# A change to a kernel

A Trainium2 kernel in raw Bass. Each change is traced through the code before it is run; then its result is given, and at the end why.

## The inputs

From the reference program:

~~~python
kernel_name = 'mk_early_fusion_d1_tok_img512_r4_7e329e'
~~~

The reference program's inputs, by name, type and shape:

~~~text
x: float32 [8, 1, 128, 128]
txt: float32 [8, 128, 128]
L0_tok_W1_w: float32 [128, 256]
L0_tok_W1_b: float32 [128]
L0_tok_W1_sw: float32 [128, 256]
L0_tok_W1_sb: float32 [128]
L0_tok_W2_w: float32 [128, 256]
L0_tok_W2_b: float32 [128]
L0_tok_W2_sw: float32 [128, 256]
L0_tok_W2_sb: float32 [128]
L0_tok_W3_w: float32 [128, 128]
L0_tok_W3_b: float32 [128]
L0_tok_eps_in1: float32 [256]
L0_tok_eps_out1: float32 [128]
L0_tok_eps_in2: float32 [256]
L0_tok_eps_out2: float32 [128]
L0_attn_Wq: float32 [128, 256]
L0_attn_bq: float32 [256]
L0_attn_Wk: float32 [128, 256]
L0_attn_bk: float32 [256]
L0_attn_Wv: float32 [128, 128]
L0_attn_bv: float32 [128]
L0_ffn_gate_w: float32 [8, 128]
L0_ffn_w1: float32 [8, 512, 128]
L0_ffn_w2: float32 [8, 128, 512]
L0_ffn_w3: float32 [8, 512, 128]
L0_ffn_sw1: float32 [512, 128]
L0_ffn_sw2: float32 [128, 512]
~~~

## The kernel

This version passes the check below. Parts that the changes do not touch are left out, as marked.

~~~python
import math
import numpy as np
import concourse.bass as bass
from concourse import mybir
from contextlib import ExitStack
B, IMG_SIDE, PATCH = 8, 128, 16
SIDE = IMG_SIDE // PATCH
N_IMG, N_TXT = SIDE * SIDE, 128
SEQ = N_IMG + N_TXT
D = 128
T = B * SEQ // 128
PAIRS = B // 2
TJ = 3
PT = TJ * 128
HEADS, DH = 8, 16
HS = 2 * HEADS
HSC = 8
LAM = 0.5
KC = PATCH * PATCH // 128
E, I = 8, 512
IC = I // 128
SLOT_TILES = (B * SEQ + E * 127) // 128
EPS = 1e-5
NPART = 3
Q_PARTS = (0, 1, 2, 0, 1, 0)
K_PARTS = (2, 1, 0, 1, 0, 0)
Q_COPIES = ((48, 0, 32), (80, 0, 16))
K_COPIES = ((48, 16, 32), (80, 32, 16))
SROWS = 16 * len(K_PARTS)
SHALF = SEQ - 128
W_COLS = dict(wq=2 * D, wk=2 * D, wv=D, w3=D, sw1=I, sw2=IC * D, gate=E)
C_COLS = dict(ident=128, ones=128, tri=128, pe=128, tile_no=SLOT_TILES, prio=E, token=T)
XW = D + 1
HB = XW + D
NSEP = 4
# ... lines 36 to 42 stand in the diff
def columns(cols):
    at, out = 0, {}
    for name, n in cols.items():
        out[name] = slice(at, at + n)
        at += n
    return out, at
def build_kernel(nc, xT, txt, wn, npack, rows, wpack, cpack, w13, w2, out):
# ... lines 50 to 55 left out
    hx_dram = nc.dram_tensor("hx_scratch", [B * SEQ + 1, XW], F32, kind="Internal").ap()
    hb_dram = nc.dram_tensor("hb_scratch", [B * SEQ + 1, HB], F32, kind="Internal").ap()
    ctx = ExitStack()
    with ctx:
        def sb(name, shape, dt=F32):
            return ctx.enter_context(nc.sbuf_tensor(name, shape, dt))
        def sem(name):
            return ctx.enter_context(nc.semaphore(name))
        bank = [ctx.enter_context(nc.psum_tensor(f"bank{i}", [128, 512], F32)) for i in range(8)]
        NST = 3
        SF = HS * PT // 2
# ... lines 67 to 74 left out
        x_sb = free_k[:, 0:1024].rearrange("p (c t) -> p c t", c=KC)
        wn_sb = free_k[:, 1024:2048].rearrange("p (m c n) -> p m c n", m=4, c=KC)
        np_sb = sb("np_sb", [128, NN])
        rows_sb = sb("rows_sb", [128, 2, 128])
# ... lines 79 to 82 left out
        def C(name):
            return c_sb[:, CC[name]]
# ... lines 85 to 87 left out
        noise = sb("noise", [128, 6])
# ... lines 89 to 92 left out
        wt = free_k[:, 2048:2304].rearrange("p (c n) -> p c n", c=KC)
        w1n = free_k[:, 2304:2560].rearrange("p (c n) -> p c n", c=KC)
        w2n = free_k[:, 2560:2816].rearrange("p (c n) -> p c n", c=KC)
        bn_ = sb("bn_", [128, 2])
        bq4 = sb("bq4", [128, 2])
        peb = sb("peb", [128, 128])
        g_sb = free_q[:, 0:512]
        inner = free_q[:, 512:1024]
        gm = free_q[:, 1024:1536]
        ex = free_q[:, 1536:2048]
        mu = free_q[:, 2048:2560]
        mr = free_q[:, 2560:3072]
# ... lines 105 to 107 left out
        stats = sb("stats", [128, T, 6])
        mv = sb("mv", [128, T, 2])
        ve = sb("ve", [128, T])
        rstd = sb("rstd", [128, T])
        ln_u = sb("ln_u", [128, T])
        ln_b = sb("ln_b", [128, T])
        NF = 4
        NW = 3
        f_ring = sb("f_ring", [128, NF, PT])
        r1, r1v = sb("r1", [128, PT]), sb("r1v", [128, PT])
        parts = sb("parts", [128, NF, NPART, PT], BF16)
# ... lines 119 to 121 left out
        q_st, k_st = [[stacks[:, (2 * i + m) * 2 * SF:(2 * i + m + 1) * 2 * SF].rearrange("p (g t) -> p g t", g=HS) for i in range(NST)] for m in range(2)]
# ... lines 123 to 127 left out
        GH = TJ * HEADS // 2
# ... lines 129 to 162 left out
        def carve(where, *shape):
            space, at = spaces[where]
            n = math.prod(shape)
            spaces[where][1] += n
            v = space[:, at:at + n]
# ... lines 168 to 173 left out
        xsT = carve("exp", NXT, D)
        sA = carve("exp", 2, I)
        gT = carve("exp", 2, I)
        NY = 4
        y_sb = carve("exp", NY, D)
        AHEAD = 7
        assert spaces["stack"][1] <= 2 * SF and spaces["exp"][1] <= 2 * GH * 2 * SEQ
        ld_x, ld_wn, ld_rows, ld_wp, ld_c, ld_id, ld_np = [sem(f"ld_{n}") for n in ("x", "wn", "rows", "wp", "c", "id", "np")]
        ld_txt = [sem("ld_txt0"), sem("ld_txt1")]
        cast_done = sem("cast_done")
        wq_done = sem("wq_done")
        hi0_done, r1_done, mid0_done, mid1_done = [sem(n) for n in ("hi0_done", "r1_done", "mid0_done", "mid1_done")]
        w_ld, w_cp = sem("w_ld"), sem("w_cp")
        dve_step, pool_step = sem("dve_step"), sem("pool_step")
# ... lines 188 to 194 stand in the diff
        hn_ready, hn_act = sem("hn_ready"), sem("hn_act")
        lnb_done = sem("lnb_done")
        tr_done = sem("tr_done")
        hnT_done = sem("hnT_done")
        bq_done = sem("bq_done")
# ... lines 200 to 210 stand in the diff
        s_ready, s_max = sem("s_ready"), sem("s_max")
        mx_evac, mx_split = sem("mx_evac"), sem("mx_split")
        st_ready, exp_done = sem("st_ready"), sem("exp_done")
        av_done, av_free = sem("av_done"), [sem("av_free0"), sem("av_free1")]
# ... lines 215 to 228 left out
        STACK_DMAS = len(Q_COPIES) + len(K_COPIES)
# ... lines 230 to 243 left out
        misc_no = {item: n for n, item in enumerate(misc_order)}
# ... lines 245 to 259 left out
                return hnT_done, copies(PAIRS + n)
            return (mx_evac, 2 * p + n + 1) if kind == "max" else (out_read, TJ * p + n + 1)
        ORDER = (0, 2, 1)
        def batches(j):
# ... lines 264 to 269 stand in the diff
            h_txt = h[:, :, :].rearrange("p (a j) d -> p a j d", j=TJ)
            txt_v = txt.rearrange("(a j) n d -> n a j d", j=2)
            sp.dma_start(np_sb[:, :], npack).then_inc(ld_np, 16)
            sp.dma_start(c_sb[:, 0:256], cpack[:, 0:256]).then_inc(ld_id, 16)
# ... lines 274 to 279 stand in the diff
            for j in range(2):
                sp.dma_start(h_txt[:, 1:PAIRS, 2 * j, :], txt_v[:, 1:PAIRS, j, :]).then_inc(ld_txt[1], 16)
            def ones_rows(b):
                v = k_st[b][SROWS:SROWS + NPART, :, :].rearrange("p g t -> p (g t)").rearrange("p (a c) -> p a c", c=128)
# ... lines 284 to 305 stand in the diff
                b = p % NST
                sp.wait_ge(part_ld[b][ch], 16 * 2 * NPART * (p // NST + 1))
# ... lines 308 to 328 stand in the diff
            def load_max(p, ch):
                sp.wait_ge(mx_evac, 2 * p + ch + 1)
                if p >= NST:
                    sp.wait_ge(st_ready, TJ * HEADS * (p - NST + 1))
                sp.dma_start(q_st[p % NST][SROWS:SROWS + NPART, HSC * ch:HSC * (ch + 1), :].rearrange("p g t -> p (g t)"), mx_p[:, ch, :])\
                    .then_inc(max_ld[p % NST][ch], 16)
            for ch in range(2):
                gather_parts(1, ch)
                copy_blocks(1, ch)
            for p in range(2, PAIRS):
                load_max(p - 2, 1)
                gather_parts(p, 0)
                copy_blocks(p, 0)
                load_max(p - 1, 0)
                gather_parts(p, 1)
                copy_blocks(p, 1)
# ... lines 345 to 348 left out
            for e, at in enumerate((0, 3, 11, 14, 17, 23)):
# ... lines 350 to 353 left out
                sp.wait_ge(st_ready, TJ * HEADS * 2 + at)
# ... lines 355 to 361 left out
            hx_v = hx_dram[1:B * SEQ + 1, :].rearrange("(t p) x -> p t x", p=128)
            hb_v = hb_dram[1:B * SEQ + 1, :].rearrange("(t p) x -> p t x", p=128)
# ... lines 364 to 375 left out
        def _(pool):
            steps = [0]
            def link(ins):
                steps[0] += 1
                ins.then_inc(pool_step, 1)
                pool.wait_ge(pool_step, steps[0])
# ... lines 382 to 387 left out
            def split(r):
                pool.wait_ge(f_done, r - 3)
                pool.wait_ge(part_ld[(r // 4 - 1) % NST][r % 4 // 2], 16 * 2 * NPART * ((r // 4 - 1) // NST + 1))
                f, pr = f_ring[:, r % NF, :], parts[:, r % NF, :, :]
# ... lines 392 to 398 stand in the diff
            for dst, name in ((ident_b, "ident"), (ones_b, "ones"), (tri_b, "tri")):
                if name == "tri":
                    pool.wait_ge(ld_c, 16)
# ... lines 402 to 413 stand in the diff
            link(pool.tensor_scalar(hnj[0:N_IMG, :, 1, D], hnj[0:N_IMG, :, 1, D], 1.0, -float(N_TXT), ALU.mult, ALU.add))
            link(pool.tensor_scalar(vals[:, :, 1], C("token"), C("token")[:, 0:1], None, ALU.subtract))
            link(pool.tensor_tensor(vals[:, :, 0], C("token"), vals[:, :, 1], ALU.subtract))
            pool.tensor_scalar(vals[:, :, 0], vals[:, :, 0], 1.0, 1.0, ALU.mult, ALU.add).then_inc(ids_done, 1)
            for r in (2, 3):
                f, pr = f_ring[:, r, :], parts[:, r, :, :]
                pool.wait_ge(r1_done, r + 1)
                pool.tensor_scalar(pr[:, 1, :], f, 1.0, 0.0, ALU.mult, ALU.add).then_inc(mid1_done, 1)
# ... lines 422 to 431 stand in the diff
            for t in range(T):
                pool.wait_ge(lane_done, 1 if t < T_EARLY else 2)
                pool.tensor_scalar(lanes[:, t, :], lane_no[:, :], lane_f[:, t:t + 1], None, ALU.is_equal).then_inc(lanes_pool, 1)
            def gather(dst, src, t, done):
                pool.indirect_dma_start(out=dst, out_offset=None, in_=src, in_offset=bass.IndirectOffsetOnAxis(ap=id_u[:, t:t + 1], axis=0),
                                        bounds_check=B * SEQ, oob_is_err=False).then_inc(done, 16)
# ... lines 438 to 448 left out
            for t in range(SLOT_TILES):
                pool.wait_ge(out_id, t + 1)
                pool.wait_ge(y_cp, t + 1)
                pool.indirect_dma_start(out=out, out_offset=bass.IndirectOffsetOnAxis(ap=out_u[:, t:t + 1], axis=0), in_=y_sb[:, t % NY, :], in_offset=None,
                                        bounds_check=B * SEQ - 1, oob_is_err=False).then_inc(stored[t % NY], 16)
                if t + AHEAD < SLOT_TILES:
                    gather_rows(t + AHEAD)
            for i in range(NY):
# ... lines 457 to 471 stand in the diff
                    act.activation(hn[:, t, 0:D], h[:, t, :], ACT.Identity, bias=ln_b[:, t:t + 1], scale=rstd[:, t:t + 1]).then_inc(hn_act, 1)
            def copy_hnT(n):
                if n >= PAIRS:
                    act.wait_ge(misc_ready, misc_no[("hnT", 0, n - PAIRS)] + 1)
                else:
                    act.wait_ge(tr_done, copies(n))
                c = PT * (n % PAIRS)
                src = mbank(("hnT", 0, n - PAIRS)) if n >= PAIRS else bank[(5, 4)[n % 2]]
                act.activation(hnT[:, c:c + PT], src[:, 0:PT], ACT.Copy).then_inc(hnT_done, 1)
# ... lines 481 to 489 left out
            def hi0(n):
                act.wait_ge(misc0_ready, n + 1)
                act.activation(parts[:, n, 0, :], bank[PROJ0_BANKS[n]][:, 0:PT], ACT.Identity, bias=bias_of(n)).then_inc(hi0_done, 1)
            def mid0(n):
                act.wait_ge(r1_done, n + 1)
                act.activation(parts[:, n, 1, :], f_ring[:, n, :], ACT.Copy).then_inc(mid0_done, 1)
            def evac_proj(p, n):
# ... lines 497 to 499 left out
                act.wait_ge(split_done[r % NF], r // NF)
                act.activation(f_ring[:, r % NF, :], mbank(item)[:, 0:PT], ACT.Identity, bias=bias_of(n)).then_inc(f_done, 1)
            def evac_max(p, ch):
# ... lines 503 to 506 left out
                act.activation(mx_p[:, ch, :], mbank(item)[0:NPART * HSC, 0:PT], ACT.Copy).then_inc(mx_evac, 1)
# ... lines 508 to 510 left out
                act.dma_start(q_st[p % NST][SROWS:SROWS + NPART, HSC * ch:HSC * (ch + 1), :].rearrange("p g t -> p (g t)"), mx_p[:, ch, :])\
                    .then_inc(max_ld[p % NST][ch], 16)
            def exp(p, hd, i):
                g = TJ * (HEADS * p + hd) + i
                act.wait_ge(st_ready, g + 1)
                half = g // GH
                if half >= 2:
                    act.wait_ge(av_done, 3 * (half - 1))
                act.activation(p_ring[:, half % 2, TJ * (hd % 4) + ORDER[i], :, :], bank[2 + g % 2][:, 0:2 * SEQ].rearrange("p (s q) -> p s q", s=2),
                               ACT.Exp).then_inc(exp_done, 1)
# ... lines 521 to 526 left out
            exp_gate(0)
            act.wait_ge(ld_wp, 16)
            act.activation(wq_s[:, :], W("wq"), ACT.Copy, scale=DH ** -0.5).then_inc(wq_done, 1)
            exp_gate(1)
            copy_hnT0_txt()
            copy_hnT0_img()
            act.wait_ge(bq_done, 1)
            hi0(0)
            hi0(1)
            mid0(0)
# ... lines 537 to 544 stand in the diff
            normalise(LN_LAST, 2)
            copy_hnT(2)
            copy_hnT(3)
            for p in range(PAIRS):
                for hd in range(HEADS):
# ... lines 550 to 565 left out
                    if hd in TURN_HEADS and p == PAIRS - 1:
                        copy_hnT(PAIRS + TURN_HEADS.index(hd))
# ... lines 568 to 575 left out
            copy_hnT(PAIRS + 3)
# ... lines 577 to 598 left out
        def _(dve):
            steps = [0]
            def link(ins):
                steps[0] += 1
                ins.then_inc(dve_step, 1)
                dve.wait_ge(dve_step, steps[0])
            def step(ins):
                steps[0] += 1
                ins.then_inc(dve_step, 1)
                return steps[0]
            def rsqrt_steps(y, v, u):
                yield dve.tensor_scalar(y.bitcast(I32), v.bitcast(I32), -0.5, float(0x5F3759DF), ALU.mult, ALU.add)
                for _ in range(3):
                    yield dve.tensor_tensor(u, v, y, ALU.mult)
                    yield dve.scalar_tensor_tensor(u, u, -0.5, y, ALU.mult, ALU.mult)
                    yield dve.scalar_tensor_tensor(y, u, 1.5, y, ALU.add, ALU.mult)
            def rsqrt(y, v, u):
                for ins in rsqrt_steps(y, v, u):
                    link(ins)
            link(dve.memset(mv[:, :, :], 1.0))
            dve.wait_ge(ld_np, 16)
# ... lines 620 to 622 left out
            link(dve.tensor_tensor(noise[:, :], eps, nz_y[:, :], ALU.mult))
            dve.wait_ge(ld_id, 16)
            for m in range(2):
                dve.tensor_scalar(diag[:, m, :], ident, noise[:, 4 + m:5 + m], None, ALU.mult).then_inc(diag_done, 1)
            hj = h[:, :, :].rearrange("p (a j) d -> p a j d", j=TJ)
            def ln_stats(ts):
                for t in ts:
                    ins = dve.bn_stats(stats[:, t, :], h[:, t, :])
                link(ins)
                for t in ts:
                    ins = dve.bn_aggr(mv[:, t, :], stats[:, t, :])
                link(ins)
            def ln_rstd(sl):
                link(dve.tensor_scalar(ve[:, sl], mv[:, sl, 1], EPS, None, ALU.add))
                rsqrt(rstd[:, sl], ve[:, sl], ln_u[:, sl])
            def ln_bias(sl):
                dve.scalar_tensor_tensor(ln_b[:, sl], mv[:, sl, 0], -1.0, rstd[:, sl], ALU.mult, ALU.mult).then_inc(lnb_done, 1)
            def ln_apply(ts):
# ... lines 641 to 683 stand in the diff
                pb = peb[:, :].rearrange("p (a d) -> p a d", a=1).to_broadcast([128, n, D])
                src = bank[4] if i == 0 else bank[5]
                at = D * (i == 2)
                link(dve.tensor_tensor(hj[:, a0:a0 + n, 1, :], src[:, at:at + n * D].rearrange("p (a d) -> p a d", a=n), pb, ALU.add))
            def bias_of(n):
                return N("bk")[:, n // 2:n // 2 + 1] if n % 2 else bq4[:, n // 2:n // 2 + 1]
            def rest0(n):
                dve.wait_ge(hi0_done, n + 1)
                dve.scalar_tensor_tensor(f_ring[:, n, :], bank[PROJ0_BANKS[n]][:, 0:PT], bias_of(n), parts[:, n, 0, :], ALU.add, ALU.subtract)\
                    .then_inc(r1_done, 1)
            def low0(n):
                dve.wait_ge(mid0_done, n + 1)
                dve.wait_ge(r1_done, n + 1)
                dve.tensor_tensor(parts[:, n, 2, :], f_ring[:, n, :], parts[:, n, 1, :], ALU.subtract).then_inc(split_done[n], 1)
            def take_v(p):
                item = ("proj", p, 4)
                dve.wait_ge(misc_ready, misc_no[item] + 1)
                bv = rows_sb[:, 1:2, :].rearrange("p a (h d) -> p a h d", d=DH).to_broadcast([128, TJ, HEADS, DH])
                dve.tensor_tensor(vaug[:, TJ * p:TJ * (p + 1), :, 0:DH], mbank(item)[:, 0:PT].rearrange("p (j h d) -> p j h d", j=TJ, d=DH),
                                  bv, ALU.add).then_inc(v_done, 1)
# ... lines 704 to 711 left out
            def split_steps(p, ch):
                dve.wait_ge(s_max, TJ * HEADS * p + GH * (ch + 1))
# ... lines 714 to 720 left out
                dve.wait_ge(dve_step, n)
                n = step(dve.tensor_tensor(mx_r[:, :, :], src, mx_s[:, ch, :, 0, :], ALU.subtract))
                yield
                dve.wait_ge(dve_step, n)
                n = step(dve.tensor_copy(mx_s[:, ch, :, 1, :], mx_r[:, :, :]))
                yield
                dve.wait_ge(dve_step, n)
# ... lines 728 to 737 left out
            def join_steps(p):
# ... lines 739 to 742 left out
                yield link(dve.scalar_tensor_tensor(o2v, ov[:, :, 1, :], -LAM, ov[:, :, 0, :], ALU.mult, ALU.add))
                yield link(dve.tensor_tensor(hp, hp, o2v, ALU.add))
                yield ln_stats(range(TJ * p, TJ * (p + 1)))
            def out_join(p):
                for _ in join_steps(p):
                    pass
            def choose(i):
                dve.wait_ge(lg_mm, i + 1)
                sl = (slice(0, T_EARLY), slice(T_EARLY, T))[i]
                n = sl.stop - sl.start
                def wide(ap):
                    return ap.rearrange("p (t a) -> p t a", a=1).to_broadcast([128, n, E])
                lgv = bank[RANK_BANK][:, E * sl.start:E * sl.stop].rearrange("p (t e) -> p t e", e=E)
                prio = C("prio").rearrange("p (a e) -> p a e", a=1).to_broadcast([128, n, E])
                link(dve.tensor_reduce(mxl[:, sl], lgv, AX.X, ALU.max))
                link(dve.tensor_tensor(oh[:, sl, :], lgv, wide(mxl[:, sl]), ALU.is_ge))
                link(dve.tensor_tensor(oh[:, sl, :], oh[:, sl, :], prio, ALU.mult))
                link(dve.tensor_reduce(mxl[:, sl], oh[:, sl, :], AX.X, ALU.max))
                link(dve.tensor_tensor(oh[:, sl, :], oh[:, sl, :], wide(mxl[:, sl]), ALU.is_equal))
                dve.tensor_copy(oh_b[:, sl, :], oh[:, sl, :]).then_inc(oh_done, 1)
            def lane_of(i):
                dve.wait_ge(rank_mm, i + 1)
                sl = (slice(0, T_EARLY), slice(T_EARLY, T))[i]
                rankv = bank[RANK_BANK][:, 128 + E * sl.start:128 + E * sl.stop].rearrange("p (t e) -> p t e", e=E)
                link(dve.tensor_tensor(lg[:, sl, :], rankv, oh[:, sl, :], ALU.mult))
                link(dve.tensor_reduce(rk[:, sl], lg[:, sl, :], AX.X, ALU.add))
                link(dve.tensor_copy(rk_i[:, sl], rk[:, sl]))
                link(dve.tensor_scalar(rk_i[:, sl], rk_i[:, sl], 7, None, ALU.arith_shift_right))
                link(dve.tensor_copy(hi_f[:, sl], rk_i[:, sl]))
                dve.scalar_tensor_tensor(lane_f[:, sl], hi_f[:, sl], -128.0, rk[:, sl], ALU.mult, ALU.add).then_inc(lane_done, 1)
            def lane_numbers():
                dve.wait_ge(lane_mm, 1)
                dve.tensor_copy(lane_no[:, :], bank[RANK_BANK][:, 384:512]).then_inc(lane_no_done, 1)
# ... lines 776 to 815 stand in the diff
                for t in LN_LAST:
                    n = step(dve.bn_stats(stats[:, t, :], h[:, t, :]))
                yield
                dve.wait_ge(dve_step, n)
                for t in LN_LAST:
                    n = step(dve.bn_aggr(mv[:, t, :], stats[:, t, :]))
                yield
                dve.wait_ge(dve_step, n)
                n = step(dve.tensor_scalar(ve[:, sl], mv[:, sl, 1], EPS, None, ALU.add))
                yield
                dve.wait_ge(dve_step, n)
                for ins in rsqrt_steps(rstd[:, sl], ve[:, sl], ln_u[:, sl]):
                    n = step(ins)
                    yield
                    dve.wait_ge(dve_step, n)
                yield ln_bias(sl)
            splitting, last_norm = iter(()), last_norm_steps()
            for a in range(TJ * HEADS):
                if a == GH - 2:
# ... lines 835 to 841 stand in the diff
            for p in range(PAIRS):
                for hd in range(HEADS):
                    if p + 1 < PAIRS:
                        for i in range(TJ):
                            row_max(p + 1, hd, i)
                            for _ in range(1 + (i == 1)):
                                next(splitting, None)
                            if p == 2 and hd in (1, 2, 3) and i == 1:
                                next(joining)
                        if hd % 4 == 3:
                            splitting = split_steps(p + 1, hd // 4)
                    elif hd == 0:
                        for _ in splitting:
                            pass
# ... lines 856 to 892 left out
            dve.tensor_tensor(tile_v[:, :, :, :], tile_oh[:, :, :].rearrange("p t (a n) -> p t a n", a=1).to_broadcast([128, T, 2, SLOT_TILES]),
                              vals[:, :, :].rearrange("p t (v a) -> p t v a", a=1).to_broadcast([128, T, 2, SLOT_TILES]), ALU.mult).then_inc(tile_done, 1)
# ... lines 895 to 899 left out
            def add_shared(tc):
                dve.wait_ge(sh_y, tc + 1)
                hv4 = h[:, 4 * tc:4 * tc + 4, :].rearrange("p t d -> p (t d)")
                dve.tensor_tensor(hv4, bank[SY_BANKS[tc]][:, :], hv4, ALU.add).then_inc(sh_add, 1)
# ... lines 904 to 907 left out
            dve.tensor_tensor(id_u[:, :], inv[:, SLOT_TILES:2 * SLOT_TILES], id_lo[:, :], ALU.add).then_inc(id_done, 1)
# ... lines 909 to 917 left out
            def gate(t):
# ... lines 919 to 922 left out
                dve.tensor_tensor(gT[:, t % 2, :], bank[UP_BANKS[1][t % 2]][:, :], sA[:, t % 2, :], ALU.mult).then_inc(gated, 1)
            def add_base(t):
# ... lines 925 to 929 left out
                dve.tensor_tensor(y_sb[:, t % NY, :], bank[Y_BANKS[t % 2]][:, 0:D], (x_first if t < NSEP else xs)[:, t, XW:HB], ALU.add).then_inc(y_cp, 1)
# ... lines 931 to 942 left out
        def _(pe):
            pe.wait_ge(ld_id, 16)
            pe.wait_ge(diag_done, 2)
            for m in range(2):
# ... lines 947 to 958 stand in the diff
                pe.wait_ge(ld_wp, 16)
                for a in ((0,), (1,), range(2, PAIRS))[i]:
                    dst = bank[5][:, D * (a - 1):D * a] if i else bank[4][:, 0:D]
                    ins = pe.matmul(dst, g_sb[:, 128 * a:128 * (a + 1)], W("w3"), start=True, stop=True)
                ins.then_inc(h_mm, 1)
            def transposes(n):
# ... lines 965 to 967 left out
                elif n < PAIRS:
                    pe.wait_ge(hn_act, len(LN_TEXT) + n - 1)
# ... lines 970 to 989 left out
            def proj0(n, img):
                pe.wait_ge(hnT_done, 2 if img else 1)
                pe.wait_ge(wq_done, 1)
                if n >= 2:
                    pe.wait_ge(act_done, 1)
                tok = [bank[PROJ0_BANKS[n]][:, 0:PT].rearrange("p (j t) -> p j t", j=TJ), hnT[:, 0:PT].rearrange("p (j t) -> p j t", j=TJ)]
                dst, src = [v[:, 1, :] if img else v[:, 0:TJ:2, :] for v in tok]
                ins = pe.matmul(dst, weight_of(n), src, start=True, stop=True)
                if img:
                    ins.then_inc(misc0_ready, 1)
# ... lines 1000 to 1005 left out
            def proj(p, n):
                tok = slice(PT * p, PT * (p + 1))
# ... lines 1008 to 1015 left out
                ins.then_inc(misc_ready, 1)
            def score(p, hd, i):
                g = TJ * (HEADS * p + hd) + i
# ... lines 1019 to 1025 stand in the diff
                    pe.wait_ge(s_max, g - 1)
                for s in range(2):
                    for r0, rn, bb in batches(j):
                        ins = pe.matmul(bank[g % 2][r0:r0 + rn, SEQ * s:SEQ * (s + 1)],
                                        q_st[p % NST][0:SROWS, 2 * hd + s, 128 * j + r0:128 * j + r0 + rn],
                                        k_st[p % NST][0:SROWS, 2 * hd + s, SEQ * bb:SEQ * (bb + 1)], start=True, stop=True)
                ins.then_inc(s_ready, 1)
            def max_rows(p, ch):
# ... lines 1034 to 1037 left out
                for j in range(TJ):
                    ins = pe.matmul(mbank(item)[0:NPART * HSC, 128 * j:128 * (j + 1)], mx_s[:, ch, j, :, :].rearrange("p s g -> p (s g)"), ident_b[:, :],
                                    start=True, stop=True)
                ins.then_inc(misc_ready, 1)
            def score_t(p, hd, i):
                g = TJ * (HEADS * p + hd) + i
                j = ORDER[i]
                if g % GH == 0:
                    pe.wait_ge(max_ld[p % NST][hd // 4], 16 * (p // NST + 1))
                    pe.wait_ge(ones_done, 16 * NST)
                if g == 0:
                    pe.wait_ge(act_done, 3)
                if g >= 2:
                    pe.wait_ge(exp_done, g - 1)
                for s in range(2):
                    for r0, rn, bb in batches(j):
                        ins = pe.matmul(bank[2 + g % 2][r0:r0 + rn, SEQ * s:SEQ * (s + 1)],
                                        k_st[p % NST][0:SROWS + NPART, 2 * hd + s, 128 * j + r0:128 * j + r0 + rn],
                                        q_st[p % NST][0:SROWS + NPART, 2 * hd + s, SEQ * bb:SEQ * (bb + 1)], start=True, stop=True)
                ins.then_inc(st_ready, 1)
            def weigh(half, u):
                p, hg = divmod(half, 2)
                pe.wait_ge(exp_done, GH * (half + 1) - 2 + u)
# ... lines 1061 to 1105 left out
            def ranks(i):
# ... lines 1107 to 1110 left out
                last = c1 // E - 1
                for u in range(last + 1):
                    a = max(c0, E * u)
                    ins = pe.matmul(rank[:, a:c1], (ones_b if u else tri_b)[:, :], ohv[:, a - E * u:c1 - E * u], start=(u == 0), stop=(u == last))
# ... lines 1115 to 1124 left out
            def sh_out(tc, rows=range(4)):
# ... lines 1126 to 1128 left out
                elif tc == 1:
# ... lines 1130 to 1132 left out
                for i in rows:
# ... lines 1134 to 1136 left out
                if rows[-1] == 3:
                    ins.then_inc(sh_y, 1)
            gates(0, 0)
            gates(0, 1)
            gates(1, 0)
# ... lines 1142 to 1152 stand in the diff
            proj(1, 0)
            for g in range(TJ * HEADS):
                if g in (1, 3, 5, 8):
                    proj(1, (1, 3, 5, 8).index(g) + 1)
                if g == 4:
                    image_tokens(2)
                if g == GH + 5:
# ... lines 1160 to 1164 left out
            for p in range(PAIRS):
                for hd in range(HEADS):
# ... lines 1167 to 1186 left out
                    last = p == PAIRS - 1
# ... lines 1188 to 1261 left out
            for t in range(SLOT_TILES):
# ... lines 1263 to 1267 left out
                last = t + 1 == SLOT_TILES
# ... lines 1269 to 1278 left out
def layouts(inputs):
# ... lines 1280 to 1283 left out
    wn = np.stack([g("tok_" + n).T.reshape(KC, 128, 128).transpose(1, 0, 2) for n in ("W1_w", "W1_sw", "W2_w", "W2_sw")], axis=1)
# ... lines 1285 to 1291 left out
    rows = np.stack([g("tok_W3_b"), g("attn_bv")])[None]
# ... lines 1293 to 1319 left out
~~~

## The check

Each version is built for the chip and then run in the instruction-level simulator with its race detector on. The run must end, and the outputs must be finite and agree with the reference within bounds. A version can fail by a data race, a semaphore race, a deadlock, NaN or inf, wrong values, a read of memory that it has not written, or a refusal by the build. The simulator fills memory that was never written with NaN and refuses most reads of bytes that still belong to an earlier tile.

## Change 1, to the kernel above

~~~diff
--- before.py
+++ after.py
@@ -36,7 +36,6 @@
 T_EARLY = 6
 NO_TOKEN = 4096.0
 GROUPS = (slice(0, 2 * N_IMG), slice(2 * N_IMG, 4 * N_IMG), slice(4 * N_IMG, B * N_IMG))
-REST = slice(2 * N_IMG, B * N_IMG)
 LN_FIRST, LN_TEXT, LN_LAST = (3, 4, 5), (6, 8, 9, 11), (7, 10)
 MISH_TOP = (math.exp(20.0) + 2.0) * math.exp(20.0)
 N_COLS = dict(ei1=KC, ei2=KC, eo1=1, eo2=1, b1=1, sb1=1, b2=1, sb2=1, bq=2, bk=2)
@@ -188,7 +187,7 @@
         diag_done, eo_mm = sem("diag_done"), sem("eo_mm")
         noisy = sem("noisy")
         tok_mm = sem("tok_mm")
-        inner_done, mr_done, rec_done = sem("inner_done"), sem("mr_done"), sem("rec_done")
+        inner_done = sem("inner_done")
         ex_done = sem("ex_done")
         act_done = sem("act_done")
         h_mm = sem("h_mm")
@@ -200,11 +199,12 @@
         misc_ready, misc0_ready = sem("misc_ready"), sem("misc0_ready")
         out_read = sem("out_read")
         f_done = sem("f_done")
-        hi_done = sem("hi_done")
+        hi_done, mid_done = sem("hi_done"), sem("mid_done")
         split_done = [sem(f"split_done{i}") for i in range(NF)]
         part_ld = [[sem(f"part_ld{i}{c}") for c in range(2)] for i in range(NST)]
         stack_ld = [[sem(f"stack_ld{i}{c}") for c in range(2)] for i in range(NST)]
         max_ld = [[sem(f"max_ld{i}{c}") for c in range(2)] for i in range(NST)]
+        quarter_ld = sem("quarter_ld")
         init_done = sem("init_done")
         ones_done = sem("ones_done")
         v_done = sem("v_done")
@@ -264,6 +264,16 @@
             return {0: [(0, 128, 0)], 1: [(0, SHALF, 0), (SHALF, 128 - SHALF, 1)], 2: [(0, 128, 1)]}[j]
         def copies(n):
             return n + 2
+        def tok_bank(i, m):
+            at = GROUPS[i].start - (GROUPS[1].start if i else 0)
+            return bank[2 * (i > 0) + m][:, at:at + GROUPS[i].stop - GROUPS[i].start]
+        def part0(eng, m, part):
+            st, order = ((q_st[0], Q_PARTS), (k_st[0], K_PARTS))[m]
+            j = order.index(part)
+            eng.dma_start(st[16 * j:16 * (j + 1), 0:HSC, :].rearrange("p g t -> p (g t)"), parts[:, m, part, :]).then_inc(part_ld[0][0], 16)
+        def copy_quarter(eng, st, to, at, n, first):
+            g = slice(0, HSC // 2) if first else slice(HSC // 2, HSC)
+            eng.dma_start(st[to:to + n, g, :], st[at:at + n, g, :]).then_inc(quarter_ld if first else stack_ld[0][0], 16)
         block = ctx.enter_context(nc.Block())
         @block.sync
         def _(sp):
@@ -274,6 +284,7 @@
             sp.dma_start(wn_sb, wn).then_inc(ld_wn, 16)
             for j in range(2):
                 sp.dma_start(h[:, 2 * j, :], txt[j, :, :]).then_inc(ld_txt[0], 16)
+            sp.dma_start(x_sb[:, :, 2 * N_IMG:], xT[:, :, 2 * N_IMG:]).then_inc(ld_x, 16)
             sp.dma_start(c_sb[:, 256:CN], cpack[:, 256:CN]).then_inc(ld_c, 16)
             sp.dma_start(wp_sb[:, :], wpack).then_inc(ld_wp, 16)
             sp.dma_start(rows_sb[:, :, :], rows.to_broadcast([128, 2, 128])).then_inc(ld_rows, 16)
@@ -284,22 +295,30 @@
                 o = ones_b[SROWS:SROWS + NPART, :].rearrange("p (a c) -> p a c", a=1).to_broadcast([NPART, HS * PT // 128, 128])
                 sp.dma_start(v, o).then_inc(ones_done, 16)
             def gather_pair0():
-                for part in range(NPART):
-                    for m, st, order in ((0, q_st[0], Q_PARTS), (1, k_st[0], K_PARTS)):
-                        if part < 2:
-                            sp.wait_ge((hi0_done, mid0_done)[part], m + 1)
-                        else:
-                            sp.wait_ge(split_done[m], 1)
-                        j = order.index(part)
-                        sp.dma_start(st[16 * j:16 * (j + 1), 0:HSC, :].rearrange("p g t -> p (g t)"), parts[:, m, part, :]).then_inc(part_ld[0][0], 16)
+                for m in range(2):
+                    sp.wait_ge(hi0_done, m + 1)
+                    part0(sp, m, 0)
+                for m in range(2):
+                    sp.wait_ge(mid0_done, m + 1)
+                    part0(sp, m, 1)
+                sp.wait_ge(split_done[0], 1)
+                part0(sp, 0, 2)
+            def copies_q0(first):
+                sp.wait_ge(part_ld[0][0], 16 * 2 * NPART)
+                for to, at, n in Q_COPIES:
+                    copy_quarter(sp, q_st[0], to, at, n, first)
             def gather_parts(p, ch):
                 b = p % NST
                 if p >= NST:
                     sp.wait_ge(st_ready, TJ * HEADS * (p - NST + 1))
                 for m, st, order in ((0, q_st[b], Q_PARTS), (1, k_st[b], K_PARTS)):
                     r = 4 * p + 2 * ch + m
-                    sp.wait_ge(split_done[r % NF], r // NF + 1)
-                    for j, part in enumerate(order[0:NPART]):
+                    for part in range(NPART):
+                        j = order.index(part)
+                        if part < 2:
+                            sp.wait_ge((hi_done, mid_done)[part], r - 3)
+                        else:
+                            sp.wait_ge(split_done[r % NF], r // NF + 1)
                         sp.dma_start(st[16 * j:16 * (j + 1), HSC * ch:HSC * (ch + 1), :].rearrange("p g t -> p (g t)"),
                                      parts[:, r % NF, part, :]).then_inc(part_ld[b][ch], 16)
             def copy_blocks(p, ch):
@@ -308,21 +327,26 @@
                 for st, copies in ((q_st[b], Q_COPIES), (k_st[b], K_COPIES)):
                     for to, at, n in copies:
                         sp.dma_start(st[to:to + n, HSC * ch:HSC * (ch + 1), :], st[at:at + n, HSC * ch:HSC * (ch + 1), :]).then_inc(stack_ld[b][ch], 16)
-            def gather_second():
-                for part in range(NPART):
-                    for m, st, order in ((0, q_st[0], Q_PARTS), (1, k_st[0], K_PARTS)):
-                        if part < 2:
-                            sp.wait_ge((hi0_done, mid1_done)[part], (3, 1)[part] + m)
-                        else:
-                            sp.wait_ge(split_done[2 + m], 1)
-                        j = order.index(part)
-                        sp.dma_start(st[16 * j:16 * (j + 1), HSC:HS, :].rearrange("p g t -> p (g t)"), parts[:, 2 + m, part, :]).then_inc(part_ld[0][1], 16)
+            def gather_second(part, m):
+                if part < 2:
+                    sp.wait_ge((hi0_done, mid1_done)[part], (3, 1)[part] + m)
+                else:
+                    sp.wait_ge(split_done[2 + m], 1)
+                st, order = ((q_st[0], Q_PARTS), (k_st[0], K_PARTS))[m]
+                j = order.index(part)
+                sp.dma_start(st[16 * j:16 * (j + 1), HSC:HS, :].rearrange("p g t -> p (g t)"), parts[:, 2 + m, part, :]).then_inc(part_ld[0][1], 16)
             sp.wait_ge(cast_done, CASTS)
             ones_rows(0)
             ones_rows(1)
             gather_pair0()
-            copy_blocks(0, 0)
-            gather_second()
+            gather_second(0, 0)
+            gather_second(0, 1)
+            gather_second(1, 0)
+            copies_q0(True)
+            copies_q0(False)
+            gather_second(1, 1)
+            gather_second(2, 0)
+            gather_second(2, 1)
             copy_blocks(0, 1)
             sp.wait_ge(h_mm, 3)
             ones_rows(2)
@@ -392,7 +416,8 @@
                 pool.tensor_scalar(pr[:, 0, :], f, 1.0, 0.0, ALU.mult, ALU.add).then_inc(hi_done, 1)
                 pool.wait_ge(hi_done, r - 3)
                 link(pool.tensor_tensor(r1[:, :], f, pr[:, 0, :], ALU.subtract))
-                link(pool.tensor_scalar(pr[:, 1, :], r1[:, :], 1.0, 0.0, ALU.mult, ALU.add))
+                pool.tensor_scalar(pr[:, 1, :], r1[:, :], 1.0, 0.0, ALU.mult, ALU.add).then_inc(mid_done, 1)
+                pool.wait_ge(mid_done, r - 3)
                 pool.tensor_tensor(pr[:, 2, :], r1[:, :], pr[:, 1, :], ALU.subtract).then_inc(split_done[r % NF], 1)
                 pool.wait_ge(split_done[r % NF], r // NF + 1)
             pool.wait_ge(ld_id, 16)
@@ -402,12 +427,6 @@
                 pool.tensor_copy(dst[:, :], C(name)).then_inc(cast_done, 1)
             pool.wait_ge(init_done, INIT)
             pool.wait_ge(cast_done, CASTS)
-            last = GROUPS[2]
-            pool.wait_ge(ex_done, 2)
-            link(pool.tensor_scalar(gm[:, last], ex[:, last], 1.0, 2.0, ALU.mult, ALU.add))
-            link(pool.tensor_tensor(mu[:, last], gm[:, last], ex[:, last], ALU.mult))
-            link(pool.tensor_scalar(mu[:, last], mu[:, last], MISH_TOP, 0.0, ALU.min, ALU.add))
-            pool.tensor_scalar(mr[:, last], mu[:, last], 1.0, 2.0, ALU.mult, ALU.add).then_inc(mr_done, 1)
             hnj = hn[:, :, :].rearrange("p (a j) x -> p a j x", j=TJ)
             link(pool.tensor_copy(hn[:, :, D], C("token")))
             link(pool.tensor_scalar(hnj[:, :, 0, D], hnj[:, :, 0, D], 1.0, float(N_IMG), ALU.mult, ALU.add))
@@ -422,10 +441,6 @@
                 pool.wait_ge(mid1_done, r - 1)
                 pool.tensor_tensor(pr[:, 2, :], f, pr[:, 1, :], ALU.subtract).then_inc(split_done[r], 1)
                 pool.wait_ge(split_done[r], 1)
-            pool.wait_ge(rec_done, 1)
-            link(pool.tensor_tensor(mu[:, last], mu[:, last], ex[:, last], ALU.mult))
-            pool.tensor_tensor(g_sb[:, last], mu[:, last], inner[:, last], ALU.mult).then_inc(act_done, 1)
-            pool.wait_ge(act_done, 3)
             for r in range(4, 4 * PAIRS):
                 split(r)
             pool.wait_ge(lane_no_done, 1)
@@ -457,15 +472,17 @@
                 pool.wait_ge(stored[i], 16 * len(range(i, SLOT_TILES, NY)))
         @block.scalar
         def _(act):
-            act.dma_start(x_sb, xT).then_inc(ld_x, 16)
+            act.dma_start(x_sb[:, :, GROUPS[0]], xT[:, :, GROUPS[0]]).then_inc(ld_x, 16)
             def exp_gate(i):
-                c = (GROUPS[0], REST)[i]
-                n = c.stop - c.start
-                act.wait_ge(noisy, 3)
+                c = GROUPS[i]
                 act.wait_ge(tok_mm, 2 * i + 1)
-                act.activation(ex[:, c], bank[2 * i][:, 0:n], ACT.Exp, bias=bn_[:, 0:1]).then_inc(ex_done, 1)
+                act.activation(ex[:, c], tok_bank(i, 0), ACT.Exp, bias=bn_[:, 0:1]).then_inc(ex_done, 1)
                 act.wait_ge(tok_mm, 2 * i + 2)
-                act.activation(inner[:, c], bank[2 * i + 1][:, 0:n], ACT.Identity, bias=bn_[:, 1:2]).then_inc(inner_done, 1)
+                act.activation(inner[:, c], tok_bank(i, 1), ACT.Identity, bias=bn_[:, 1:2]).then_inc(inner_done, 1)
+            def copies_k0(first):
+                act.wait_ge(part_ld[0][0], 16 * 2 * NPART)
+                for to, at, n in K_COPIES:
+                    copy_quarter(act, k_st[0], to, at, n, first)
             def normalise(ts, k):
                 act.wait_ge(lnb_done, k)
                 for t in ts:
@@ -537,8 +554,13 @@
             mid0(1)
             hi0(2)
             hi0(3)
+            act.wait_ge(split_done[1], 1)
+            part0(act, 1, 2)
+            exp_gate(2)
+            copies_k0(True)
+            copies_k0(False)
+            copy_hnT(1)
             normalise(LN_TEXT, 1)
-            copy_hnT(1)
             for n in range(4):
                 evac_proj(1, n)
             evac_max(0, 0)
@@ -641,43 +663,52 @@
                 for t in ts:
                     dve.tensor_scalar(hn[:, t, 0:D], h[:, t, :], mv[:, t, 0:1], rstd[:, t:t + 1], ALU.subtract, ALU.mult)\
                         .then_inc(hn_ready, 1)
-            dve.wait_ge(ld_wn, 16)
-            dve.wait_ge(eo_mm, 1)
-            for m, wdst in enumerate((w1n, w2n)):
-                for kc in range(KC):
-                    ins = dve.scalar_tensor_tensor(wt[:, kc, :], bank[6][:, 128 * m:128 * (m + 1)], noise[:, 2 * m + kc:2 * m + kc + 1],
-                                                   wn_sb[:, 2 * m + 1, kc, :], ALU.mult, ALU.mult)
-                link(ins)
-                dve.tensor_tensor(wdst[:, :, :], wt[:, :, :], wn_sb[:, 2 * m, :, :], ALU.add).then_inc(noisy, 1)
-                dve.wait_ge(noisy, m + 1)
+            def norm_steps(sl):
+                n = step(dve.tensor_scalar(ve[:, sl], mv[:, sl, 1], EPS, None, ALU.add))
+                yield
+                dve.wait_ge(dve_step, n)
+                for ins in rsqrt_steps(rstd[:, sl], ve[:, sl], ln_u[:, sl]):
+                    n = step(ins)
+                    yield
+                    dve.wait_ge(dve_step, n)
             for m, (bb, ss) in enumerate((("b1", "sb1"), ("b2", "sb2"))):
                 ins = dve.scalar_tensor_tensor(bn_[:, m:m + 1], N(ss), noise[:, 4 + m:5 + m], N(bb), ALU.mult, ALU.add)
             ins.then_inc(noisy, 1)
             dve.tensor_scalar(bq4[:, :], N("bq"), DH ** -0.5, None, ALU.mult).then_inc(bq_done, 1)
-            dve.wait_ge(noisy, 3)
-            def tok_bank(i, m):
-                at = GROUPS[i].start - (REST.start if i else 0)
-                return bank[2 * (i > 0) + m][:, at:at + GROUPS[i].stop - GROUPS[i].start]
-            def both_factors(i):
+            dve.wait_ge(ld_wn, 16)
+            dve.wait_ge(eo_mm, 1)
+            def noisy_weights(m, wdst, beside=iter(())):
+                for kc in range(KC):
+                    n = step(dve.scalar_tensor_tensor(wt[:, kc, :], bank[6][:, 128 * m:128 * (m + 1)], noise[:, 2 * m + kc:2 * m + kc + 1],
+                                                      wn_sb[:, 2 * m + 1, kc, :], ALU.mult, ALU.mult))
+                    next(beside, None)
+                dve.wait_ge(dve_step, n)
+                dve.tensor_tensor(wdst[:, :, :], wt[:, :, :], wn_sb[:, 2 * m, :, :], ALU.add).then_inc(noisy, 1)
+                next(beside, None)
+                dve.wait_ge(noisy, m + 2)
+            noisy_weights(0, w1n)
+            dve.wait_ge(ld_txt[0], 32)
+            ln_stats((0, 2))
+            norm_txt = norm_steps(slice(0, TJ, 2))
+            noisy_weights(1, w2n, norm_txt)
+            def mish(i, beside=iter(())):
                 c = GROUPS[i]
-                dve.wait_ge(inner_done, 2 if i else 1)
-                return dve.scalar_tensor_tensor(inner[:, c], tok_bank(i, 0), bn_[:, 0:1], inner[:, c], ALU.add, ALU.mult)
-            def mish(i):
-                c = GROUPS[i]
-                dve.wait_ge(ex_done, 2 if i else 1)
-                link(dve.scalar_tensor_tensor(mu[:, c], ex[:, c], 2.0, ex[:, c], ALU.add, ALU.mult))
-                link(dve.tensor_scalar(mr[:, c], mu[:, c], MISH_TOP, 2.0, ALU.min, ALU.add))
+                dve.wait_ge(ex_done, i + 1)
+                n = step(dve.scalar_tensor_tensor(mu[:, c], ex[:, c], 2.0, ex[:, c], ALU.add, ALU.mult))
+                next(beside, None)
+                dve.wait_ge(dve_step, n)
+                n = step(dve.tensor_scalar(mr[:, c], mu[:, c], MISH_TOP, 2.0, ALU.min, ALU.add))
+                next(beside, None)
+                dve.wait_ge(dve_step, n)
                 n = step(dve.reciprocal(ex[:, c], mr[:, c]))
-                m = step(both_factors(i))
-                dve.wait_ge(dve_step, n)
-                link(dve.scalar_tensor_tensor(mu[:, c], mu[:, c], MISH_TOP, ex[:, c], ALU.min, ALU.mult))
-                dve.wait_ge(dve_step, m)
+                dve.wait_ge(inner_done, i + 1)
+                m = step(dve.scalar_tensor_tensor(inner[:, c], tok_bank(i, 0), bn_[:, 0:1], inner[:, c], ALU.add, ALU.mult))
+                dve.wait_ge(dve_step, n)
+                n = step(dve.scalar_tensor_tensor(mu[:, c], mu[:, c], MISH_TOP, ex[:, c], ALU.min, ALU.mult))
+                next(beside, None)
+                dve.wait_ge(dve_step, n)
                 dve.tensor_tensor(g_sb[:, c], mu[:, c], inner[:, c], ALU.mult).then_inc(act_done, 1)
-            def mish_last():
-                c = GROUPS[2]
-                link(both_factors(2))
-                dve.wait_ge(mr_done, 1)
-                dve.reciprocal(ex[:, c], mr[:, c]).then_inc(rec_done, 1)
+                next(beside, None)
             def image_tokens(i):
                 a0, n = ((0, 1), (1, 1), (2, PAIRS - 2))[i]
                 dve.wait_ge(h_mm, i + 1)
@@ -776,40 +807,56 @@
             def ln_scale(t0, t1):
                 ln_rstd(slice(t0, t1))
                 ln_apply(range(t0, t1))
-            dve.wait_ge(ld_txt[0], 32)
-            ln_stats((0, 2))
-            link(dve.tensor_scalar(ve[:, 0:TJ:2], mv[:, 0:TJ:2, 1], EPS, None, ALU.add))
-            steps_txt = rsqrt_steps(rstd[:, 0:TJ:2], ve[:, 0:TJ:2], ln_u[:, 0:TJ:2])
-            for _ in range(3):
-                link(next(steps_txt))
-            mish(0)
-            for ins in steps_txt:
-                link(ins)
+            mish(0, norm_txt)
+            next(norm_txt, None)
             dve.wait_ge(ld_rows, 16)
             dve.wait_ge(ld_c, 16)
-            link(dve.tensor_tensor(peb[:, :], C("pe"), rows_sb[:, 0, :], ALU.add))
-            image_tokens(0)
-            ln_apply((0,))
-            ln_stats((1,))
-            ln_apply((2,))
-            ln_rstd(slice(1, 2))
+            n = step(dve.tensor_tensor(peb[:, :], C("pe"), rows_sb[:, 0, :], ALU.add))
+            next(norm_txt, None)
+            dve.wait_ge(dve_step, n)
+            def image_norm():
+                yield image_tokens(0)
+                n = step(dve.bn_stats(stats[:, 1, :], h[:, 1, :]))
+                yield
+                dve.wait_ge(dve_step, n)
+                n = step(dve.bn_aggr(mv[:, 1, :], stats[:, 1, :]))
+                yield
+                dve.wait_ge(dve_step, n)
+                yield from norm_steps(slice(1, 2))
+            TEXT = (3, 5) + LN_TEXT
+            def text_steps():
+                yield from norm_txt
+                for t in (0, 2):
+                    yield ln_apply((t,))
+                dve.wait_ge(ld_txt[1], 32)
+                for t in TEXT:
+                    n = step(dve.bn_stats(stats[:, t, :], h[:, t, :]))
+                    yield
+                dve.wait_ge(dve_step, n)
+                for t in TEXT:
+                    n = step(dve.bn_aggr(mv[:, t, :], stats[:, t, :]))
+                    yield
+                dve.wait_ge(dve_step, n)
+            text = text_steps()
+            for _ in image_norm():
+                next(text, None)
             ln_apply((1,))
-            mish(1)
+            mish(1, text)
+            for _ in text:
+                pass
             rest0(0)
             rest0(1)
             low0(0)
             low0(1)
             rest0(2)
             rest0(3)
-            dve.wait_ge(ld_txt[1], 32)
-            ln_stats((3, 5) + LN_TEXT)
             image_tokens(1)
             ln_stats((4,))
             ln_rstd(slice(TJ, T))
             ln_apply(LN_FIRST)
             ln_bias(slice(TJ, T))
-            mish_last()
             take_v(0)
+            mish(2)
             def last_norm_steps():
                 sl = slice(7, 11, 3)
                 yield image_tokens(2)
@@ -835,7 +882,7 @@
                     take_v(1)
                 row_max(0, a // TJ, a % TJ)
                 next(splitting, None)
-                if a >= 3:
+                for _ in range((a >= 3) + (a >= GH + 4)):
                     next(last_norm, None)
                 if (a + 1) % GH == 0:
                     splitting = split_steps(0, a // GH)
@@ -947,12 +994,13 @@
                 ins = pe.matmul(bank[6][:, 128 * m:128 * (m + 1)], C("ones"), diag[:, m, :], start=True, stop=True)
             ins.then_inc(eo_mm, 1)
             def gates(i, m):
-                c = (GROUPS[0], REST)[i]
-                n = c.stop - c.start
-                pe.wait_ge(ld_x, 16)
-                pe.wait_ge(noisy, m + 1)
+                c = GROUPS[i]
+                pe.wait_ge(ld_x, 32 if i else 16)
+                pe.wait_ge(noisy, m + 2)
+                if i == 2:
+                    pe.wait_ge(act_done, 2)
                 for kc in range(KC):
-                    ins = pe.matmul(bank[2 * i + m][:, 0:n], (w1n, w2n)[m][:, kc, :], x_sb[:, kc, c], start=(kc == 0), stop=(kc == KC - 1))
+                    ins = pe.matmul(tok_bank(i, m), (w1n, w2n)[m][:, kc, :], x_sb[:, kc, c], start=(kc == 0), stop=(kc == KC - 1))
                 ins.then_inc(tok_mm, 1)
             def image_tokens(i):
                 pe.wait_ge(act_done, i + 1)
@@ -1019,7 +1067,10 @@
                 j = ORDER[i]
                 if g < 2:
                     pe.wait_ge(r1_done, 3 + g)
-                if g % GH == 0:
+                if g == 0:
+                    pe.wait_ge(part_ld[0][0], 16 * 2 * NPART)
+                    pe.wait_ge(quarter_ld, 16 * STACK_DMAS)
+                elif g % GH == 0 or g == GH // 2:
                     pe.wait_ge(part_ld[p % NST][hd // 4], 16 * 2 * NPART * (p // NST + 1))
                     pe.wait_ge(stack_ld[p % NST][hd // 4], 16 * STACK_DMAS * (p // NST + 1))
                 if g >= 2:
@@ -1142,11 +1193,16 @@
             gates(1, 1)
             image_tokens(0)
             transposes0_txt()
-            for n in range(4):
-                proj0(n, False)
+            proj0(0, False)
             transposes0_img()
-            for n in range(4):
-                proj0(n, True)
+            proj0(1, False)
+            proj0(0, True)
+            proj0(1, True)
+            for img in (False, True):
+                for n in (2, 3):
+                    proj0(n, img)
+            gates(2, 0)
+            gates(2, 1)
             proj(0, 4)
             image_tokens(1)
             transposes(1)
~~~

### Trace

1. The diff, in order.
- `REST` is removed. `mr_done` and `rec_done` go; `mid_done` and `quarter_ld` are added.
- Helpers: `tok_bank` (banks 0 to 3) moves here from the DVE block; `part0` and `copy_quarter` are new.
- SP loads `x_sb[:, :, 2 * N_IMG:]` and increments `ld_x`.
- SP: pair-0 gathers and copies are re-ordered; `gather_parts` waits on `hi_done`/`mid_done`.
- Pool: `split` increments `mid_done`; the group 2 mish work is removed.
- ACT: loads only `GROUPS[0]` of `x_sb`, drops `noisy` 3, gains `exp_gate(2)`, `part0`, `copies_k0`, and an earlier `copy_hnT(1)`.
- DVE: `noisy` counts shift by one; the norms become generators, interleaved with `mish`.
- PE: `gates` waits and banks, `score` waits, and the `proj0` order change.

2. `REST` and the dropped semaphores. Their old uses in `exp_gate`, `gates`, `tok_bank`, `mish_last` and Pool are all rewritten in the diff. Nothing printed still names them.

3. `tok_bank`. With N_IMG = 64 the groups are 0:128, 128:256 and 256:512. Group 0 sits in banks 0/1 at columns 0:128. Group 1 sits in banks 2/3 at 0:128, and group 2 in the same banks at 128:384, inside 512. Could `gates(2, m)` with start=True collide with readers of group 1? PE waits `act_done` 2, the last instruction of `mish(1)`, which followed `ex_done` 2 and `inner_done` 2, so both ACT reads and the DVE read are finished. Group 1 never accumulates again, so cleared written-bits cost nothing.

4. The `x_sb` loads. ACT issues `act.dma_start(x_sb[:, :, GROUPS[0]], ...).then_inc(ld_x, 16)`. SP issues `sp.dma_start(x_sb[:, :, 2 * N_IMG:], ...).then_inc(ld_x, 16)` after the noise pack, the constants, `wn` and two text loads, with no wait among the printed lines before it. `ld_x` is one semaphore from the list `[sem(f"ld_{n}") ...]`. PE runs `pe.wait_ge(ld_x, 32 if i else 16)`.
For i = 0 the value needed is 16. Which increments produce it? If ACT's load lands first, its 16 do. If SP's lands first, SP's 16 do, while columns 0:128 of `x_sb` may not yet be written. A mixture is possible too, such as 8 from each. The Trainium skill's DMA page says exactly this of two DMAs in flight on one semaphore: early engine completions of one can fill the count of the other, and the issuing engines share the same 16 DMA engines without ordering.

5. Does another wait order the two loads before `gates(0, 0)`? Its other wait is `noisy` 2, reached after `ld_np`, `ld_id`, `ld_wn` and `eo_mm`. These cover the noise, constant and weight loads, but neither `x_sb` load. SP waits for nothing from ACT before its issue, and ACT's load is the first line of its block. SP issuing several transfers earlier makes it likely, not certain, that ACT's lands first; issue order is not completion order. The wait for 16 therefore can be met by increments of two unordered DMAs. The suspicion stands. The waits for i = 1 and 2 need 32, the full sum, and are sound.

6. Other shared counts. `part_ld[0][0]` receives five DMAs from SP and one from ACT; every reader waits 16 * 2 * 3 = 96, the full sum. `quarter_ld` receives two from SP and two from ACT, and PE waits 16 * 4 = 64. `stack_ld[0][0]` likewise receives 64. None of these has a partial wait.

7. Quarter copies. `first` covers groups 0:4, heads 0 and 1, score steps g = 0 to 5. At g = 6 = GH // 2 PE waits `stack_ld` for the rest. At g = 12 the normal wait for channel 1 follows. The middle trip and the boundary agree.

8. `gather_parts` and Pool. For r = 4, `hi_done` 1 and `mid_done` 1 match r - 3; for r = 15, both need 12, and Pool gives 12. Pool waits for `mid_done` before the low part reads `pr[:, 1, :]`. `split_done` keeps its meaning. Closed.

9. Noise counts. `noisy` is 1 after the biases, 2 after `w1n`, 3 after `w2n`. PE waits m + 2, and the `bn_` writes come earlier on DVE, so `tok_mm` carries them to ACT. `wt` is rewritten for m = 1 only after `noisy` 2.

10. DVE generators. `norm_steps` yields 1 + 10 = 11 times. `noisy_weights(1)` takes 3, `mish(0)` takes 4, then two single calls make 9; `text` takes the last two. `image_norm` yields 14 times: two norm steps, `ln_apply` of 0 and 2, ten text statistics. `ln_apply((1,))` therefore is third in `hn_ready`, after tiles 0 and 2. Each resumed generator first waits on its own recorded step. In `mish` the later recorded step exceeds `m`, so `inner` is also covered.

11. Deadlock question. ACT waits `split_done[1]`, given by DVE `low0(1)`, which precedes `mish(2)`. `exp_gate(2)` needs `tok_mm` 6 from PE, which needs `act_done` 2 and the `proj0` calls, all earlier on DVE and ACT. `copies_k0` needs 96, of which SP's last part follows `split_done[0]`. `copy_hnT(1)` needs PE `transposes(1)`, whose wait for n = 1 is in left-out lines; tiles 3, 4, 5 come from DVE `ln_apply(LN_FIRST)`, not from ACT's normalise. No cycle appears in the printed lines.

12. Weighing. The one fault found is the wait of 16 on `ld_x`, shared by two unordered DMAs. It exists on every schedule as an ambiguous wait, at PE's first `gates(0, 0)`, early in the run. The underlying unordered access to `x_sb` is the same fault seen as a data race, but the semaphore wait is met first. The forecast is a semaphore race.

Verdict before the run: it fails with a semaphore race (chance of passing: 7 in 100).

### Result

The version failed with a semaphore race.

~~~text
SemaphoreRace: PE (I-2499) waits for semaphore $100 ld_x >= 16, which can be met by Activation (I-621) (incremented it to 16) and also by SP (I-57) (incremented it to 32): on hardware the wait may pass after either.
~~~

## Trying a fix

Steps 4 and 5 of the trace found this fault: PE's `ld_x >= 16` in `gates(0, 0)` can be met by Activation (I-621, to 16) or by SP (I-57, to 32). Each load of `x_sb` needs its own semaphore, waited for by the groups that read it.

~~~diff
--- before.py
+++ after.py
@@ -189,4 +189,5 @@
         tok_mm = sem("tok_mm")
         inner_done = sem("inner_done")
+        ld_xr = sem("ld_xr")
         ex_done = sem("ex_done")
         act_done = sem("act_done")
@@ -285,5 +286,5 @@
             for j in range(2):
                 sp.dma_start(h[:, 2 * j, :], txt[j, :, :]).then_inc(ld_txt[0], 16)
-            sp.dma_start(x_sb[:, :, 2 * N_IMG:], xT[:, :, 2 * N_IMG:]).then_inc(ld_x, 16)
+            sp.dma_start(x_sb[:, :, 2 * N_IMG:], xT[:, :, 2 * N_IMG:]).then_inc(ld_xr, 16)
             sp.dma_start(c_sb[:, 256:CN], cpack[:, 256:CN]).then_inc(ld_c, 16)
             sp.dma_start(wp_sb[:, :], wpack).then_inc(ld_wp, 16)
@@ -996,5 +997,5 @@
             def gates(i, m):
                 c = GROUPS[i]
-                pe.wait_ge(ld_x, 32 if i else 16)
+                pe.wait_ge(ld_xr if i else ld_x, 16)
                 pe.wait_ge(noisy, m + 2)
                 if i == 2:
~~~

`ld_x` now counts only the Activation load of columns 0:128, and `ld_xr` only SP's load of columns 128:512, which groups 1 and 2 read. Each wait for 16 is a full sum from one DMA. The patch adds one semaphore where the change removed two and added two. The main risk is a later fault that the early stop hid, in the interleaved generators or the split copies; their counts agree in the printed lines. Chance of passing: 85 in 100.

The patched version passed the check.

The run confirms that `ld_x` and `ld_xr`, each with one DMA behind it, close the fault for the check; the patched version was not run on a chip. The patch cures the fault and gives up nothing of the change. The cause's "Each load of `x_sb` needs its own semaphore" is too strong: `pe.wait_ge(ld_x, 32)` for every group is also a full sum, but would hold group 0 for SP's load.

## Why change 1 failed

The Trainium skill's page on DMA gives the rule: DMAs in flight that share a semaphore can fill each other's counts through early engine completions, and only the full total proves that the data landed. By that page a chip would be exposed too: `gates(0, 0)` could read columns 0:128 of `x_sb` before they land (not run). Before the change one DMA loaded `x_sb`, so 16 was the full total.

The trace in hindsight. The forecast was right. Steps 4 and 5 decided it: the wait for 16 with two unordered producers, and no other wait covering either `x_sb` load.

Step 10 holds on a recount of "two norm steps, `ln_apply` of 0 and 2, ten text statistics". `TEXT` has six tiles, so the fourteen calls are the last two norm yields, two `ln_apply`, six `bn_stats` and four `bn_aggr`. `norm_txt` has eleven yields, of which nine are spent before `text` starts: three in `noisy_weights(1)`, four in `mish(0)` and two single calls. Its sentence "Each resumed generator first waits on its own recorded step" is too broad: inside the two loops over `TEXT` nothing waits between tiles. That is harmless, because the tiles are independent and the wait after each loop takes the last recorded step.

Step 6 is false beyond pair 0. With `NST = 3`, pair 3 uses buffer 0 again, so `part_ld[0][0]` receives six more DMAs and `stack_ld[0][0]` four more, and the readers of pair 3 wait for 192 and 128. The waits for 96 and 64 remain sound: SP issues those later DMAs only after `st_ready` 24, which PE reaches after the `score` steps that wait for the first counts.

Step 11 rested on left-out lines for `transposes(1)`. The patched version keeps the quarter copies, the noise counts and the DVE interleaving, and it passed, which settles those doubts for the check.

To carry over. When one DMA is split into two that increment the same semaphore, on one queue or on two, check every wait below the new total. Unless the increment that the wait does not count is ordered after the wait, or after the increments that it counts, each half needs its own semaphore or the wait needs the full total.
